# A change to a kernel

A Trainium2 kernel in Tile for eight cores. Each change is traced through the code before it is run; then its result is given, and at the end why.

## The inputs

From the reference program:

~~~python
kernel_name = 'mk_adj_resnorm_d2_adj_r2_7364a3'
~~~

The reference program's inputs, by name, type and shape, before any split over the cores:

~~~text
x: bfloat16 [16, 512, 512]
adj: bfloat16 [16, 512, 512]
L0_gnn_Wq: bfloat16 [512, 512]
L0_gnn_Wk: bfloat16 [512, 512]
L0_gnn_Wv: bfloat16 [512, 512]
L0_gnn_Wo: bfloat16 [512, 512]
L1_gnn_router_w: bfloat16 [512, 4]
L1_gnn_router_b: bfloat16 [4]
L1_gnn_expert_w: bfloat16 [4, 512, 512]
L1_gnn_bn_gamma: bfloat16 [4, 512]
L1_gnn_bn_beta: bfloat16 [4, 512]
~~~

## The kernel

This version passes the check below.

~~~python
import concourse.bass as bass
import concourse.replica_groups as rg
from concourse import mybir
from concourse.libnrt import PhysicalAddress
from concourse.masks import make_identity
AF = mybir.ActivationFunctionType
ALU = mybir.AluOpType
AX = mybir.AxisListType
F32 = mybir.dt.float32
BF = mybir.dt.bfloat16
I32 = mybir.dt.int32
ENG = mybir.EngineType
NB = 2
D = 512
C = 4
H = 16
SCALE = 512 ** -0.5
EPS = 1e-5
ALL = ("core_a", "core_b", "hbm")
def input_shard_spec():
    return {"x": (ALL, None, None), "adj": (ALL, None, None)}
def _phys(logical):
    return PhysicalAddress.from_phys(rg.logical_to_physical_core_id(logical, 0))
def _mask(a, b):
    return rg.get_dma_mask_from_physical(a.phys, b.phys)
def kernel(tc, ins, outs):
    nc = tc.nc
    out = outs[0]
    x, adj = ins["x"], ins["adj"]
    PS = bass.MemoryType.PSUM
    from contextlib import ExitStack
    with ExitStack() as st:
        const = st.enter_context(tc.tile_pool(name="const", bufs=1))
        big = st.enter_context(tc.tile_pool(name="big", bufs=1))
        work = st.enter_context(tc.tile_pool(name="work", bufs=6))
        small = st.enter_context(tc.tile_pool(name="small", bufs=8))
        psS = st.enter_context(tc.tile_pool(name="psS", bufs=3, space=PS))
        psM = st.enter_context(tc.tile_pool(name="psM", bufs=2, space=PS))
        nc.scalar.preload_act_table_set("natural_log_exp_and_others")
        def nat(ap):
            return ap.rearrange("(c p) d -> p c d", p=128)
        xn = [big.tile([128, C, D], BF, name=f"xn{b}") for b in range(NB)]
        an = [big.tile([128, C, D], BF, name=f"an{b}", tag=f"an{b}") for b in range(NB)]
        wn = {k: big.tile([128, C, D], BF, name=f"wn_{k}", tag=f"wn_{k}") for k in "qkvo"}
        Wd = {k: nat(ins["L0_gnn_W" + k][:, :]) for k in "qkvo"}
        nc.sync.dma_start(out=xn[0][:], in_=nat(x[0]))
        for k in "qk":
            nc.sync.dma_start(out=wn[k][:, 0:1, :], in_=Wd[k][:, 0:1, :])
        nc.sync.dma_start(out=an[0][:], in_=nat(adj[0]))
        for k in "qk":
            nc.sync.dma_start(out=wn[k][:, 1:C, :], in_=Wd[k][:, 1:C, :])
        nc.sync.dma_start(out=wn["v"][:], in_=Wd["v"])
        nc.sync.dma_start(out=xn[1][:], in_=nat(x[1]))
        nc.sync.dma_start(out=an[1][:], in_=nat(adj[1]))
        nc.sync.dma_start(out=wn["o"][:], in_=Wd["o"])
        ident = const.tile([128, 128], BF, name="ident")
        make_identity(nc, ident[:])
        ones = const.tile([128, D], BF, name="ones")
        nc.vector.memset(ones[:], 1.0)
        rw = const.tile([128, C, 4], BF, name="rw")
        rb = const.tile([128, 4], BF, name="rb")
        gb = const.tile([8, D], BF, name="gb")
        nc.sync.dma_start(out=rw[:], in_=ins["L1_gnn_router_w"].rearrange("(c p) e -> p c e", p=128))
        nc.sync.dma_start(
            out=rb[:], in_=ins["L1_gnn_router_b"].rearrange("(o e) -> o e", o=1).broadcast_to([128, 4]))
        nc.sync.dma_start(out=gb[0:4, :], in_=ins["L1_gnn_bn_gamma"][:, :])
        nc.sync.dma_start(out=gb[4:8, :], in_=ins["L1_gnn_bn_beta"][:, :])
        iota = const.tile([128, 4], F32, name="iota")
        for e in range(4):
            nc.vector.memset(iota[:, e:e + 1], float(e))
        WT = {k: const.tile([128, C, D], BF, name=f"WT_{k}") for k in "qkvo"}
        gbT = const.tile([128, C, 8], F32, name="gbT")
        xT = [big.tile([128, C, D], BF, name=f"xT{b}", tag=f"xT{b}") for b in range(NB)]
        aT = [big.tile([128, C, D], BF, name=f"aT{b}") for b in range(NB)]
        E = [big.tile([128, C, D], BF, name=f"E{b}", tag=f"E{b}") for b in range(NB)]
        QT = [big.tile([128, C, D], BF, name=f"QT{b}", tag=f"QT{b}") for b in range(NB)]
        KT = [big.tile([128, C, D], BF, name=f"KT{b}", tag=f"KT{b}") for b in range(NB)]
        V = [big.tile([128, C, H, 33], BF, name=f"V{b}") for b in range(NB)]
        on = [big.tile([128, C, D], BF, name=f"on{b}", tag="wn_" + "vo"[b]) for b in range(NB)]
        rall = [const.tile([128, C, C, 4], F32, name=f"rall{b}") for b in range(NB)]
        for b in range(NB):
            nc.gpsimd.memset(V[b][:, :, :, 32:33], 1.0)
        oT = [big.tile([128, C, D], BF, name=f"oT{b}") for b in range(NB)]
        x1 = [big.tile([128, C, D], BF, name=f"x1_{b}", tag=f"QT{b}") for b in range(NB)]
        YT = [big.tile([128, C, D], BF, name=f"YT{b}", tag=f"xT{b}") for b in range(NB)]
        gT = [big.tile([128, C, D], BF, name=f"gT{b}", tag=f"an{b}") for b in range(NB)]
        We = [big.tile([128, C, D], BF, name=f"We{b}", tag="wn_" + "qk"[b]) for b in range(NB)]
        NST = 32
        stat = const.tile([128, NST], F32, name="stat")
        nc.vector.memset(stat[:], 0.0)
        oneh = [const.tile([128, 4], F32, name=f"oneh{b}") for b in range(NB)]
        eps = const.tile([128, 1], F32, name="eps")
        nc.vector.memset(eps[:], EPS)
        ones_f = const.tile([128, 128], F32, name="ones_f")
        nc.vector.memset(ones_f[:], 1.0)
        warm = psM.tile([128, D], F32, name="warm", tag="mm")
        for _ in range(9):
            nc.tensor.matmul(warm[:], ones[:, 0:128], ones[:], start=True, stop=True)
        mode = ["S"]
        post = ["v"]
        rot = [0]
        def bank(shape, dt, name):
            rot[0] += 1
            if mode[0] == "S" and rot[0] % 4:
                return psS.tile(shape, dt, name=name, tag="S")
            return psM.tile(shape, dt, name=name, tag="mm")
        def copy(eng, out, in_):
            if eng == "a":
                nc.scalar.copy(out=out, in_=in_)
            else:
                nc.vector.tensor_copy(out=out, in_=in_)
        def t_x(b, kc, eng="v"):
            tp = bank([128, D], BF, "tp")
            for c in range(C):
                nc.tensor.transpose(tp[:, c * 128:(c + 1) * 128], xn[b][:, c, kc * 128:(kc + 1) * 128], ident[:])
            copy(eng, xT[b][:, kc, :], tp[:])
        def t_adj(b, kc):
            tp = bank([128, D], BF, "tp")
            for c in range(C):
                nc.tensor.transpose(tp[:, c * 128:(c + 1) * 128], an[b][:, c, kc * 128:(kc + 1) * 128], ident[:])
            nc.vector.tensor_copy(out=aT[b][:, kc, :], in_=tp[:])
            nc.scalar.activation(E[b][:, kc, :], aT[b][:, kc, :], AF.Exp, scale=2.0)
        def t_w(k, c, eng="v"):
            tp = bank([128, C, 128], BF, "tp")
            for kc in range(C):
                nc.tensor.transpose(tp[:, kc, :], wn[k][:, c, kc * 128:(kc + 1) * 128], ident[:])
            copy(eng, WT[k][:, :, c * 128:(c + 1) * 128], tp[:])
        def p_T(dst, w, b, g, eng="v"):
            ps = bank([128, D], F32, "pj")
            for kc in range(C):
                nc.tensor.matmul(ps[:], WT[w][:, kc, g * 128:(g + 1) * 128], xT[b][:, kc, :],
                                 start=kc == 0, stop=kc == C - 1)
            copy(eng, dst[:, g, :], ps[:])
        def p_V(b, mc):
            ps = bank([128, D], F32, "pj")
            for kc in range(C):
                nc.tensor.matmul(ps[:], xT[b][:, kc, mc * 128:(mc + 1) * 128], WT["v"][:, kc, :],
                                 start=kc == 0, stop=kc == C - 1)
            copy("v", V[b][:, mc, :, 0:32], ps[:].rearrange("p (h d) -> p h d", d=32))
        cnt = [0]
        S_of, P_of = {}, {}
        def emit_S(u):
            b, g, mc = u
            S_of[u] = [psS.tile([128, 2, D], F32, name="S", tag="S") for _ in range(2)]
            for j in range(4):
                nc.tensor.matmul(S_of[u][j // 2][:, j % 2, :], KT[b][32 * j:32 * j + 32, g, mc * 128:(mc + 1) * 128],
                                 QT[b][32 * j:32 * j + 32, g, :], start=True, stop=True, tile_position=(32 * j, 0))
        def emit_exp(u):
            P_of[u] = work.tile([128, C, D], BF, name="P", bufs=7)
            for hf in range(2):
                nc.scalar.activation(P_of[u][:, 2 * hf:2 * hf + 2, :], S_of[u][hf][:], AF.Exp, scale=SCALE)
            del S_of[u]
        def emit_mult(u, hf):
            b, g, mc = u
            np_ = 1 + (mc + 1) % 2
            for eng, j0, j1 in ([(nc.vector, 2, 4)] if hf else [(nc.gpsimd, 0, np_), (nc.vector, np_, 2)]):
                if j0 == j1:
                    continue
                ebc = E[b][:, mc, :].rearrange("p (o n) -> p o n", o=1).broadcast_to([128, j1 - j0, D])
                eng.tensor_tensor(out=P_of[u][:, j0:j1, :], in0=P_of[u][:, j0:j1, :], in1=ebc, op=ALU.mult)
        def emit_PV(b, g, np_):
            os_ps = psM.tile([128, 2, 4, 33], F32, name="os_ps", tag="mm")
            for i in range(2):
                for j in range(4):
                    n0 = (2 * np_ + i) * 128
                    for mc in range(C):
                        nc.tensor.matmul(os_ps[:, i, j, :], P_of[(b, g, mc)][:, j, n0:n0 + 128],
                                         V[b][:, mc, 4 * g + j, :], start=mc == 0, stop=mc == C - 1)
            r = rall[b][:, g, 2 * np_:2 * np_ + 2, :]
            nc.vector.reciprocal(out=r, in_=os_ps[:, :, :, 32])
            nc.vector.tensor_tensor(
                out=on[b][:, 2 * np_:2 * np_ + 2, g * 128:(g + 1) * 128].rearrange("p c (h d) -> p c h d", d=32),
                in0=os_ps[:, :, :, 0:32],
                in1=r.rearrange("p c (h o) -> p c h o", o=1).broadcast_to([128, 2, 4, 32]), op=ALU.mult)
        def t_o(b, g):
            tp = bank([128, D], BF, "tp")
            for c in range(C):
                nc.tensor.transpose(tp[:, c * 128:(c + 1) * 128], on[b][:, c, g * 128:(g + 1) * 128], ident[:])
            copy("v", oT[b][:, g, :], tp[:])
        def ln_bn(src):
            s6 = small.tile([128, 6], F32, name="s6")
            nc.vector.bn_stats(out=s6[:], in_=src)
            mv = small.tile([128, 2], F32, name="mv")
            nc.vector.bn_aggr(out=mv[:], in_=s6[:])
            return mv
        def ln_rs(mv):
            r = small.tile([128, 1], F32, name="rs")
            nc.scalar.activation(r[:], mv[:, 1:2], AF.Ln, bias=eps[:])
            nc.scalar.activation(r[:], r[:], AF.Exp, scale=-0.5)
            return mv, r
        def ln_stats(src):
            return ln_rs(ln_bn(src))
        def ln_apply(dst, src, mvr):
            mv, r = mvr
            nc.vector.tensor_scalar(out=dst, in0=src, scalar1=mv[:, 0:1], scalar2=r[:], op0=ALU.subtract,
                                    op1=ALU.mult)
        z_of = {}
        def oproj(b, c):
            ps = bank([128, D], F32, "z")
            direct = post[0] == "a"
            if direct:
                nc.tensor.matmul(ps[:], ident[:], xn[b][:, c, :], start=True, stop=False)
            for g in range(C):
                nc.tensor.matmul(ps[:], oT[b][:, g, c * 128:(c + 1) * 128], WT["o"][:, g, :],
                                 start=g == 0 and not direct, stop=g == C - 1)
            if direct:
                z_of[b, c] = ps, ln_bn(ps[:])
            else:
                z = work.tile([128, D], BF, name="z", bufs=4)
                nc.vector.tensor_tensor(out=z[:], in0=ps[:], in1=xn[b][:, c, :], op=ALU.add)
                z_of[b, c] = z, ln_bn(z[:])
        def x1_rs(b, c):
            z, mv = z_of[b, c]
            z_of[b, c] = z, ln_rs(mv)
        def ln_apply_act(dst, src, mvr):
            mv, r = mvr
            nm = small.tile([128, 1], F32, name="nm")
            nc.vector.scalar_tensor_tensor(out=nm[:], in0=mv[:, 0:1], scalar=-1.0, in1=r[:], op0=ALU.mult,
                                           op1=ALU.mult)
            nc.scalar.activation(dst, src, AF.Identity, scale=r[:], bias=nm[:])
        def x1_apply(b, c):
            z, mvr = z_of.pop((b, c))
            (ln_apply_act if post[0] == "a" else ln_apply)(x1[b][:, c, :], z[:], mvr)
        def router(b):
            xm_ps = bank([128, C], F32, "xm_ps")
            for kc in range(C):
                for c in range(C):
                    nc.tensor.matmul(xm_ps[:, kc:kc + 1], x1[b][:, c, kc * 128:(kc + 1) * 128], ones[:, 0:1],
                                     start=c == 0, stop=c == C - 1)
            xm = small.tile([128, C], F32, name="xm")
            nc.vector.tensor_scalar(out=xm[:], in0=xm_ps[:], scalar1=1.0 / 512, scalar2=None, op0=ALU.mult)
            xr = small.tile([128, C, 4], F32, name="xr", bufs=2)
            nc.vector.tensor_tensor(out=xr[:], in0=rw[:],
                                    in1=xm[:].rearrange("p (c o) -> p c o", o=1).broadcast_to([128, C, 4]),
                                    op=ALU.mult)
            xs = small.tile([128, 4], F32, name="xs")
            nc.vector.tensor_reduce(out=xs[:], in_=xr[:].rearrange("p c e -> p e c"), axis=AX.X, op=ALU.add)
            return xs
        def router2(b, xs):
            sc_ps = bank([128, 4], F32, "sc_ps")
            nc.tensor.matmul(sc_ps[:], ones_f[:], xs[:], start=True, stop=True)
            sc = small.tile([128, 4], F32, name="sc")
            nc.vector.tensor_tensor(out=sc[:], in0=sc_ps[:], in1=rb[:], op=ALU.add)
            mx = small.tile([128, 1], F32, name="mx")
            nc.vector.tensor_reduce(out=mx[:], in_=sc[:], axis=AX.X, op=ALU.max)
            lt = small.tile([128, 4], F32, name="lt")
            nc.vector.tensor_scalar(out=lt[:], in0=sc[:], scalar1=mx[:], scalar2=100.0, op0=ALU.is_lt, op1=ALU.mult)
            nc.vector.tensor_tensor(out=lt[:], in0=lt[:], in1=iota[:], op=ALU.add)
            idx = stat[:, 16 + b:17 + b]
            nc.vector.tensor_reduce(out=idx, in_=lt[:], axis=AX.X, op=ALU.min)
            nc.vector.tensor_scalar(out=oneh[b][:], in0=iota[:], scalar1=idx, scalar2=None, op0=ALU.is_equal)
            ii = small.tile([1, 1], I32, name="ii")
            nc.vector.tensor_copy(out=ii[:], in_=stat[0:1, 16 + b:17 + b])
            rv = nc.sync.value_load(ii[0:1, 0:1], min_val=0, max_val=3)
            src = ins["L1_gnn_expert_w"].rearrange("e (c p) k -> p e c k", p=128)
            nc.sync.dma_start(out=We[b][:], in_=src[:, bass.ds(rv, 1), :, :].rearrange("p o c k -> p (o c) k"))
        def y_mm(b, kc):
            ps = bank([128, D], F32, "y")
            for c in range(C):
                nc.tensor.matmul(ps[:], x1[b][:, c, kc * 128:(kc + 1) * 128], aT[b][:, c, :],
                                 start=c == 0, stop=c == C - 1)
            copy(post[0], YT[b][:, kc, :], ps[:])
        def yw(b, k):
            ps = bank([128, D], F32, "yw")
            for dc in range(C):
                nc.tensor.matmul(ps[:], We[b][:, dc, k * 128:(k + 1) * 128], YT[b][:, dc, :],
                                 start=dc == 0, stop=dc == C - 1)
            s6 = small.tile([128, 6], F32, name="s6")
            nc.vector.bn_stats(out=s6[:], in_=ps[:])
            mv = small.tile([128, 2], F32, name="mv")
            nc.vector.bn_aggr(out=mv[:], in_=s6[:])
            o = b * 8 + k
            nc.vector.tensor_copy(out=stat[:, o:o + 1], in_=mv[:, 0:1])
            nc.vector.scalar_tensor_tensor(out=stat[:, o + 4:o + 5], in0=mv[:, 0:1], scalar=mv[:, 0:1],
                                           in1=mv[:, 1:2], op0=ALU.mult, op1=ALU.add)
            copy(post[0], gT[b][:, k, :], ps[:])
        def t_gb():
            tpg = bank([128, C, 8], BF, "tpg")
            for kc in range(C):
                nc.tensor.transpose(tpg[:, kc, :], gb[:, kc * 128:(kc + 1) * 128], ident[0:8, 0:8])
            nc.vector.tensor_copy(out=gbT[:], in_=tpg[:])
        jobs, chain = [], []
        done_at = {}
        def job(due, cost, fn, *a):
            jobs.append((due, cost, fn, a))
        def link(name, cost, deps, fn, *a):
            chain.append((name, cost, deps, fn, a))
        def next_link(slot):
            for n, (name, cost, deps, fn, a) in enumerate(chain):
                if all(d in done_at and slot >= done_at[d] + gap for d, gap in deps):
                    del chain[n]
                    fn(*a)
                    done_at[name] = slot
                    return cost
            return None
        def pour(slot, budget):
            while budget > 0:
                cost = next_link(slot)
                if cost is None:
                    if not jobs:
                        break
                    _, cost, fn, a = jobs.pop(0)
                    fn(*a)
                budget -= cost
            return budget
        def pour_due(due):
            while any(d <= due for d, *_ in jobs):
                _, _, fn, a = jobs.pop(0)
                fn(*a)
        TC, MC = 0.35, 1.06
        QKV = {"q": QT, "k": KT}
        job(0, TC, t_adj, 0, 0)
        job(1, TC, t_adj, 0, 1)
        for k in "qk":
            job(2, TC, t_w, k, 1)
        job(3, MC, p_T, QT[0], "q", 0, 1)
        job(2, TC, t_adj, 0, 2)
        job(3, MC, p_T, KT[0], "k", 0, 1)
        job(3, TC, t_adj, 0, 3)
        for c in range(C):
            job(4, TC, t_w, "v", c)
        for mc in range(C):
            if mc < 2:
                job(4, TC, t_w, "qk"[mc], 2)
            job(4, MC, p_V, 0, mc)
        for i, k in enumerate("qk"):
            job(5, MC, p_T, QKV[k][0], k, 0, 2)
            job(9, TC, t_w, k, 3)
        for i, k in enumerate("qk"):
            job(9, MC, p_T, QKV[k][0], k, 0, 3)
            job(12, TC, t_x, 1, 2 * i)
            job(12, TC, t_x, 1, 2 * i + 1)
        for i, k in enumerate("qk"):
            job(13, MC, p_T, QKV[k][1], k, 1, 0)
            job(14 + i, TC, t_adj, 1, i)
        for i in range(C):
            job(19, MC, p_V, 1, i)
            if i < 2:
                job(16 + i, TC, t_adj, 1, 2 + i)
            job(19, TC, t_w, "o", i)
        for g in range(1, C):
            for k in "qk":
                job(13 + 4 * g, MC, p_T, QKV[k][1], k, 1, g)
        job(99, 0.1, t_gb)
        xs_of = {}
        def r1(b):
            xs_of[b] = router(b)
        def r2(b):
            router2(b, xs_of[b])
        for c in range(C):
            link(f"o{c}", MC, [("t3", 1)], oproj, 0, c)
            link(f"rs{c}", 0, [(f"o{c}", 1)], x1_rs, 0, c)
            link(f"ap{c}", 0, [(f"rs{c}", 1)], x1_apply, 0, c)
        link("r1", 0.6, [(f"ap{c}", 1) for c in range(C)], r1, 0)
        for kc in range(C):
            link(f"y{kc}", MC, [("r1", 0)], y_mm, 0, kc)
        chain.insert(-3, ("r2", 0.1, [("r1", 1)], r2, (0,)))
        for k in range(C):
            link(f"yw{k}", MC, [("r2", 2)] + [(f"y{kc}", 1) for kc in range(C)], yw, 0, k)
        chain.sort(key=lambda l: l[1])
        units = [(b, g, mc) for b in range(NB) for g in range(C) for mc in range(C)]
        with tc.manual_schedule(engines={ENG.PE, ENG.Activation, ENG.DVE, ENG.Pool}):
            for kc in range(C):
                t_x(0, kc, "av"[kc % 2])
            for k in "qk":
                t_w(k, 0, "a" if k == "q" else "v")
            p_T(QT[0], "q", 0, 0, "a")
            p_T(KT[0], "k", 0, 0, "v")
            mode[0] = "M"
            emit_S(units[0])
            emit_exp(units[0])
            pv = []
            credit = 0.0
            held = []
            for i, u in enumerate(units):
                b, g, mc = u
                pour_due(i)
                if i + 1 < len(units):
                    emit_S(units[i + 1])
                    emit_exp(units[i + 1])
                emit_mult(u, 0)
                credit = min(credit, 0) + 1.75
                jobs[0:0] = held
                held = []
                if pv:
                    credit = pour(i, credit - 1.2) + 1.2
                    emit_mult(u, 1)
                    pb, pg, ph = pv.pop(0)
                    emit_PV(pb, pg, ph)
                    credit -= 0.8
                    if ph == 1:
                        held = [(99, TC, t_o, (pb, pg))]
                        if pb == 0 and pg == C - 1:
                            done_at["t3"] = i + 1
                    credit = pour(i, credit)
                else:
                    credit = pour(i, credit - 0.8) + 0.8
                    emit_mult(u, 1)
                    credit = pour(i, credit)
                if mc == C - 1:
                    pv += [(b, g, 0), (b, g, 1)]
        with tc.manual_schedule(engines={ENG.PE}):
            mode[0] = "S"
            post[0] = "a"
            jobs[0:0] = held
            slot = len(units)
            for pb, pg, ph in pv:
                emit_PV(pb, pg, ph)
                pour(slot, MC)
                slot += 1
            t_o(1, C - 1)
            pour(slot, MC)
            b = 1
            for c in range(C):
                slot += 1
                oproj(b, c)
                x1_rs(b, c)
                x1_apply(b, c)
                pour(slot, MC)
            while jobs or chain:
                slot += 1
                pour(slot, MC)
            r1(b)
            y_mm(b, 0)
            r2(b)
            for kc in range(1, C):
                y_mm(b, kc)
            for k in range(C):
                yw(b, k)
        groups = [list(range(8))]
        every = const.tile([128, 8, NST], F32, name="every")
        with tc.collective(replica_groups=groups, shared_outs=[every[:]], sems=1) as cc:
            inc = cc.remote_dma_broadcast_einops(every[:], stat[:], remote_sem=cc.sems[0],
                                                 repeat="R p f -> S p R f")
            cc.wait_inc(cc.sems[0], inc, acquire=[every[:]])
        ab = [small.tile([128, 2, C], F32, name=f"ab{b}") for b in range(NB)]
        for b in range(NB):
            ga = small.tile([128, C, 4], F32, name="ga")
            gsel = small.tile([128, 2, C], F32, name="gsel")
            ohb = oneh[b][:].rearrange("p (o e) -> p o e", o=1).broadcast_to([128, C, 4])
            for t in range(2):
                nc.vector.tensor_tensor(out=ga[:], in0=gbT[:, :, 4 * t:4 * t + 4], in1=ohb, op=ALU.mult)
                nc.vector.tensor_reduce(out=gsel[:, t, :], in_=ga[:], axis=AX.X, op=ALU.add)
            w = small.tile([128, 8, 2], F32, name="w")
            nc.vector.tensor_scalar(out=w[:], in0=every[:, :, 16:18], scalar1=stat[:, 16 + b:17 + b], scalar2=None,
                                    op0=ALU.is_equal)
            wc = small.tile([128, 1], F32, name="wc")
            nc.vector.tensor_reduce(out=wc[:], in_=w[:], axis=AX.XY, op=ALU.add)
            nc.vector.tensor_scalar(out=wc[:], in0=wc[:], scalar1=1.0, scalar2=None, op0=ALU.max)
            nc.vector.reciprocal(out=wc[:], in_=wc[:])
            pr = small.tile([128, 8, 2, 8], F32, name="pr", bufs=1)
            nc.vector.tensor_tensor(
                out=pr[:], in0=every[:, :, 0:16].rearrange("p r (b k) -> p r b k", b=2),
                in1=w[:].rearrange("p r (b o) -> p r b o", o=1).broadcast_to([128, 8, 2, 8]), op=ALU.mult)
            sm = small.tile([128, 8], F32, name="sm")
            nc.vector.tensor_reduce(out=sm[:], in_=pr[:].rearrange("p r b k -> p k (r b)"), axis=AX.X, op=ALU.add)
            nc.vector.tensor_scalar(out=sm[:], in0=sm[:], scalar1=wc[:], scalar2=None, op0=ALU.mult)
            va = small.tile([128, C], F32, name="va")
            nc.vector.tensor_tensor(out=va[:], in0=sm[:, 0:4], in1=sm[:, 0:4], op=ALU.mult)
            nc.vector.tensor_tensor(out=va[:], in0=sm[:, 4:8], in1=va[:], op=ALU.subtract)
            nc.scalar.activation(va[:], va[:], AF.Ln, bias=eps[:])
            nc.scalar.activation(va[:], va[:], AF.Exp, scale=-0.5)
            nc.vector.tensor_tensor(out=ab[b][:, 0, :], in0=va[:], in1=gsel[:, 0, :], op=ALU.mult)
            nc.vector.tensor_tensor(out=va[:], in0=sm[:, 0:4], in1=ab[b][:, 0, :], op=ALU.mult)
            nc.vector.tensor_tensor(out=ab[b][:, 1, :], in0=gsel[:, 1, :], in1=va[:], op=ALU.subtract)
        NCH = 8
        fint = [big.tile([128, C, D], BF, name=f"fin{b}", tag=f"KT{b}") for b in range(NB)]
        fin = [fint[i // C][:, i % C, :] for i in range(NCH)]
        recv = [big.tile([128, 7, D], BF, name=f"recv{i}") for i in range(NCH)]
        for b in range(NB):
            yT = big.tile([128, C, D], BF, name="yT", tag=f"E{b}")
            for n0, n1 in ((0, 128), (128, 512)):
                for k in range(C):
                    nc.scalar.activation(yT[:, k, n0:n1], gT[b][:, k, n0:n1], AF.Relu,
                                         scale=ab[b][:, 0, k:k + 1], bias=ab[b][:, 1, k:k + 1])
            for c in range(C):
                ps = bank([128, D], F32, "z2")
                for k in range(C):
                    nc.tensor.matmul(ps[:, k * 128:(k + 1) * 128], yT[:, k, c * 128:(c + 1) * 128], ident[:],
                                     start=k == 0, stop=False)
                nc.tensor.matmul(ps[:], ident[:], x1[b][:, c, :], start=False, stop=True)
                ln_apply(fin[b * C + c], ps[:], ln_stats(ps[:]))
        ov = out.rearrange("(r b) (c p) d -> b c p r d", b=NB, p=128)
        with tc.collective(replica_groups=groups, shared_outs=[r[:] for r in recv], sems=NCH) as cc:
            for arm in tc.SwitchCoreId([ENG.Pool, ENG.SP], n=128):
                r = arm.logical % 8
                root = arm.logical - r
                dst = _phys(root)
                if r == 0:
                    cc.wait_entry_barrier(synchronizes=[])
                    n_inc = sum(_mask(_phys(root + s), dst).bit_count() for s in range(1, 8))
                    for i in range(NCH):
                        b, c = divmod(i, C)
                        nc.sync.dma_start(out=ov[b, c, :, 0, :], in_=fin[i])
                        cc.wait_inc(cc.sems[i], n_inc, acquire=[recv[i][:]])
                        nc.sync.dma_start(out=ov[b, c, :, 1:8, :], in_=recv[i][:])
                else:
                    for i in range(NCH):
                        cc.remote_dma(recv[i][:, r - 1, :], fin[i], remote_sem=cc.sems[i], pid=dst.pnc,
                                      routing_id=dst.rid, dma_engine_mask=_mask(arm.pa, dst))
~~~

## The check

Each version is built for the chip and then run in the instruction-level simulator with its race detector on. The run must end, and the outputs must be finite and agree with the reference within bounds. A version can fail by a data race, a semaphore race, a deadlock, NaN or inf, wrong values, a read of memory that it has not written, or a refusal by the build. The simulator fills memory that was never written with NaN and refuses most reads of bytes that still belong to an earlier tile. Tile gives a tile its slot at its first write; tiles of one tag take their slots in the order in which the code first writes them, while other ready work may be reordered; a deadlock over slots is found when the kernel is built.

## Change 1, to the kernel above

~~~diff
--- before.py
+++ after.py
@@ -109,34 +109,48 @@
                 nc.scalar.copy(out=out, in_=in_)
             else:
                 nc.vector.tensor_copy(out=out, in_=in_)
+        pending = []
+        def flush():
+            while pending:
+                pending.pop(0)()
+        def run(fn, *a):
+            after = fn(*a)
+            flush()
+            if after is not None:
+                pending.append(after)
+        def now(fn, *a):
+            run(fn, *a)
+            flush()
         def t_x(b, kc, eng="v"):
             tp = bank([128, D], BF, "tp")
             for c in range(C):
                 nc.tensor.transpose(tp[:, c * 128:(c + 1) * 128], xn[b][:, c, kc * 128:(kc + 1) * 128], ident[:])
-            copy(eng, xT[b][:, kc, :], tp[:])
+            return lambda: copy(eng, xT[b][:, kc, :], tp[:])
         def t_adj(b, kc):
             tp = bank([128, D], BF, "tp")
             for c in range(C):
                 nc.tensor.transpose(tp[:, c * 128:(c + 1) * 128], an[b][:, c, kc * 128:(kc + 1) * 128], ident[:])
-            nc.vector.tensor_copy(out=aT[b][:, kc, :], in_=tp[:])
-            nc.scalar.activation(E[b][:, kc, :], aT[b][:, kc, :], AF.Exp, scale=2.0)
+            def after():
+                nc.vector.tensor_copy(out=aT[b][:, kc, :], in_=tp[:])
+                nc.scalar.activation(E[b][:, kc, :], aT[b][:, kc, :], AF.Exp, scale=2.0)
+            return after
         def t_w(k, c, eng="v"):
             tp = bank([128, C, 128], BF, "tp")
             for kc in range(C):
                 nc.tensor.transpose(tp[:, kc, :], wn[k][:, c, kc * 128:(kc + 1) * 128], ident[:])
-            copy(eng, WT[k][:, :, c * 128:(c + 1) * 128], tp[:])
+            return lambda: copy(eng, WT[k][:, :, c * 128:(c + 1) * 128], tp[:])
         def p_T(dst, w, b, g, eng="v"):
             ps = bank([128, D], F32, "pj")
             for kc in range(C):
                 nc.tensor.matmul(ps[:], WT[w][:, kc, g * 128:(g + 1) * 128], xT[b][:, kc, :],
                                  start=kc == 0, stop=kc == C - 1)
-            copy(eng, dst[:, g, :], ps[:])
+            return lambda: copy(eng, dst[:, g, :], ps[:])
         def p_V(b, mc):
             ps = bank([128, D], F32, "pj")
             for kc in range(C):
                 nc.tensor.matmul(ps[:], xT[b][:, kc, mc * 128:(mc + 1) * 128], WT["v"][:, kc, :],
                                  start=kc == 0, stop=kc == C - 1)
-            copy("v", V[b][:, mc, :, 0:32], ps[:].rearrange("p (h d) -> p h d", d=32))
+            return lambda: copy("v", V[b][:, mc, :, 0:32], ps[:].rearrange("p (h d) -> p h d", d=32))
         cnt = [0]
         S_of, P_of = {}, {}
         def emit_S(u):
@@ -166,17 +180,19 @@
                     for mc in range(C):
                         nc.tensor.matmul(os_ps[:, i, j, :], P_of[(b, g, mc)][:, j, n0:n0 + 128],
                                          V[b][:, mc, 4 * g + j, :], start=mc == 0, stop=mc == C - 1)
-            r = rall[b][:, g, 2 * np_:2 * np_ + 2, :]
-            nc.vector.reciprocal(out=r, in_=os_ps[:, :, :, 32])
-            nc.vector.tensor_tensor(
-                out=on[b][:, 2 * np_:2 * np_ + 2, g * 128:(g + 1) * 128].rearrange("p c (h d) -> p c h d", d=32),
-                in0=os_ps[:, :, :, 0:32],
-                in1=r.rearrange("p c (h o) -> p c h o", o=1).broadcast_to([128, 2, 4, 32]), op=ALU.mult)
+            def after():
+                r = rall[b][:, g, 2 * np_:2 * np_ + 2, :]
+                nc.vector.reciprocal(out=r, in_=os_ps[:, :, :, 32])
+                nc.vector.tensor_tensor(
+                    out=on[b][:, 2 * np_:2 * np_ + 2, g * 128:(g + 1) * 128].rearrange("p c (h d) -> p c h d", d=32),
+                    in0=os_ps[:, :, :, 0:32],
+                    in1=r.rearrange("p c (h o) -> p c h o", o=1).broadcast_to([128, 2, 4, 32]), op=ALU.mult)
+            return after
         def t_o(b, g):
             tp = bank([128, D], BF, "tp")
             for c in range(C):
                 nc.tensor.transpose(tp[:, c * 128:(c + 1) * 128], on[b][:, c, g * 128:(g + 1) * 128], ident[:])
-            copy("v", oT[b][:, g, :], tp[:])
+            return lambda: copy("v", oT[b][:, g, :], tp[:])
         def ln_bn(src):
             s6 = small.tile([128, 6], F32, name="s6")
             nc.vector.bn_stats(out=s6[:], in_=src)
@@ -203,12 +219,14 @@
             for g in range(C):
                 nc.tensor.matmul(ps[:], oT[b][:, g, c * 128:(c + 1) * 128], WT["o"][:, g, :],
                                  start=g == 0 and not direct, stop=g == C - 1)
-            if direct:
-                z_of[b, c] = ps, ln_bn(ps[:])
-            else:
-                z = work.tile([128, D], BF, name="z", bufs=4)
-                nc.vector.tensor_tensor(out=z[:], in0=ps[:], in1=xn[b][:, c, :], op=ALU.add)
-                z_of[b, c] = z, ln_bn(z[:])
+            def after():
+                if direct:
+                    z_of[b, c] = ps, ln_bn(ps[:])
+                else:
+                    z = work.tile([128, D], BF, name="z", bufs=4)
+                    nc.vector.tensor_tensor(out=z[:], in0=ps[:], in1=xn[b][:, c, :], op=ALU.add)
+                    z_of[b, c] = z, ln_bn(z[:])
+            return after
         def x1_rs(b, c):
             z, mv = z_of[b, c]
             z_of[b, c] = z, ln_rs(mv)
@@ -259,21 +277,20 @@
             for c in range(C):
                 nc.tensor.matmul(ps[:], x1[b][:, c, kc * 128:(kc + 1) * 128], aT[b][:, c, :],
                                  start=c == 0, stop=c == C - 1)
-            copy(post[0], YT[b][:, kc, :], ps[:])
+            return lambda: copy(post[0], YT[b][:, kc, :], ps[:])
         def yw(b, k):
             ps = bank([128, D], F32, "yw")
             for dc in range(C):
                 nc.tensor.matmul(ps[:], We[b][:, dc, k * 128:(k + 1) * 128], YT[b][:, dc, :],
                                  start=dc == 0, stop=dc == C - 1)
-            s6 = small.tile([128, 6], F32, name="s6")
-            nc.vector.bn_stats(out=s6[:], in_=ps[:])
-            mv = small.tile([128, 2], F32, name="mv")
-            nc.vector.bn_aggr(out=mv[:], in_=s6[:])
-            o = b * 8 + k
-            nc.vector.tensor_copy(out=stat[:, o:o + 1], in_=mv[:, 0:1])
-            nc.vector.scalar_tensor_tensor(out=stat[:, o + 4:o + 5], in0=mv[:, 0:1], scalar=mv[:, 0:1],
-                                           in1=mv[:, 1:2], op0=ALU.mult, op1=ALU.add)
-            copy(post[0], gT[b][:, k, :], ps[:])
+            def after():
+                mv = ln_bn(ps[:])
+                o = b * 8 + k
+                nc.vector.tensor_copy(out=stat[:, o:o + 1], in_=mv[:, 0:1])
+                nc.vector.scalar_tensor_tensor(out=stat[:, o + 4:o + 5], in0=mv[:, 0:1], scalar=mv[:, 0:1],
+                                               in1=mv[:, 1:2], op0=ALU.mult, op1=ALU.add)
+                copy(post[0], gT[b][:, k, :], ps[:])
+            return after
         def t_gb():
             tpg = bank([128, C, 8], BF, "tpg")
             for kc in range(C):
@@ -289,7 +306,7 @@
             for n, (name, cost, deps, fn, a) in enumerate(chain):
                 if all(d in done_at and slot >= done_at[d] + gap for d, gap in deps):
                     del chain[n]
-                    fn(*a)
+                    run(fn, *a)
                     done_at[name] = slot
                     return cost
             return None
@@ -300,13 +317,13 @@
                     if not jobs:
                         break
                     _, cost, fn, a = jobs.pop(0)
-                    fn(*a)
+                    run(fn, *a)
                 budget -= cost
             return budget
         def pour_due(due):
             while any(d <= due for d, *_ in jobs):
                 _, _, fn, a = jobs.pop(0)
-                fn(*a)
+                run(fn, *a)
         TC, MC = 0.35, 1.06
         QKV = {"q": QT, "k": KT}
         job(0, TC, t_adj, 0, 0)
@@ -361,11 +378,11 @@
         units = [(b, g, mc) for b in range(NB) for g in range(C) for mc in range(C)]
         with tc.manual_schedule(engines={ENG.PE, ENG.Activation, ENG.DVE, ENG.Pool}):
             for kc in range(C):
-                t_x(0, kc, "av"[kc % 2])
+                now(t_x, 0, kc, "av"[kc % 2])
             for k in "qk":
-                t_w(k, 0, "a" if k == "q" else "v")
-            p_T(QT[0], "q", 0, 0, "a")
-            p_T(KT[0], "k", 0, 0, "v")
+                now(t_w, k, 0, "a" if k == "q" else "v")
+            now(p_T, QT[0], "q", 0, 0, "a")
+            now(p_T, KT[0], "k", 0, 0, "v")
             mode[0] = "M"
             emit_S(units[0])
             emit_exp(units[0])
@@ -376,8 +393,11 @@
                 b, g, mc = u
                 pour_due(i)
                 if i + 1 < len(units):
+                    if i % 4 == 3:
+                        flush()
                     emit_S(units[i + 1])
                     emit_exp(units[i + 1])
+                flush()
                 emit_mult(u, 0)
                 credit = min(credit, 0) + 1.75
                 jobs[0:0] = held
@@ -386,12 +406,12 @@
                     credit = pour(i, credit - 1.2) + 1.2
                     emit_mult(u, 1)
                     pb, pg, ph = pv.pop(0)
-                    emit_PV(pb, pg, ph)
+                    run(emit_PV, pb, pg, ph)
                     credit -= 0.8
                     if ph == 1:
                         held = [(99, TC, t_o, (pb, pg))]
                         if pb == 0 and pg == C - 1:
-                            done_at["t3"] = i + 1
+                            done_at["t3"] = i + 2
                     credit = pour(i, credit)
                 else:
                     credit = pour(i, credit - 0.8) + 0.8
@@ -399,21 +419,22 @@
                     credit = pour(i, credit)
                 if mc == C - 1:
                     pv += [(b, g, 0), (b, g, 1)]
+            flush()
         with tc.manual_schedule(engines={ENG.PE}):
             mode[0] = "S"
             post[0] = "a"
             jobs[0:0] = held
             slot = len(units)
             for pb, pg, ph in pv:
-                emit_PV(pb, pg, ph)
+                now(emit_PV, pb, pg, ph)
                 pour(slot, MC)
                 slot += 1
-            t_o(1, C - 1)
+            now(t_o, 1, C - 1)
             pour(slot, MC)
             b = 1
             for c in range(C):
                 slot += 1
-                oproj(b, c)
+                now(oproj, b, c)
                 x1_rs(b, c)
                 x1_apply(b, c)
                 pour(slot, MC)
@@ -421,12 +442,12 @@
                 slot += 1
                 pour(slot, MC)
             r1(b)
-            y_mm(b, 0)
+            now(y_mm, b, 0)
             r2(b)
             for kc in range(1, C):
-                y_mm(b, kc)
+                now(y_mm, b, kc)
             for k in range(C):
-                yw(b, k)
+                now(yw, b, k)
         groups = [list(range(8))]
         every = const.tile([128, 8, NST], F32, name="every")
         with tc.collective(replica_groups=groups, shared_outs=[every[:]], sems=1) as cc:
~~~

### Trace

1. The hunks, in the diff's order.
- New `pending`, `flush`, `run`, `now`: `run` calls `fn`, then flushes the previous evacuation, then appends its own.
- `t_x`, `t_adj`, `t_w`, `p_T`, `p_V` return their PSUM-to-SBUF copies (into xT, aT/E, WT, QT/KT, V) as closures.
- `emit_PV`, `t_o`, `oproj`, `y_mm`, `yw` do the same for on, oT, z, YT, gT and stat. `yw` now uses `ln_bn`.
- `next_link`, `pour`, `pour_due` call `run(fn, *a)`.
- The prologue uses `now`. The unit loop flushes at `i % 4 == 3` before `emit_S`, and in every slot before `emit_mult(u, 0)`.
- `done_at["t3"]` moves from `i + 1` to `i + 2`. There is a `flush()` after the loop, and `now` in the tail's direct calls.
- No semaphore, pool, tag or shape changes. The job list is unchanged.

2. PSUM slots. In mode "M" every `bank` comes from psM, tag "mm", 2 buffers. Tile N is pending while job N+1 writes the second slot; `flush()` in `run` then issues copy N, and only afterwards does job N+2 write. Two live tiles suffice. `router` takes one tile beside one pending and reads it inline. Every wait points to an instruction issued earlier, so no slot cycle is visible.

3. Prologue. `now(t_x, ...)`, `now(t_w, ...)` and `now(p_T, ...)` flush at once, so `emit_S(units[0])` reads copied QT and KT. This closes.

4. Units' reads. For `emit_S(units[4])` at i=3, `pour_due(3)` has forced both `p_T` for g=1, and `if i % 4 == 3: flush()` issues their copies. E for unit i is forced by `t_adj` due at i or earlier, and `flush()` precedes `emit_mult(u, 0)`. V of batch 0 is forced at slot 4 (due 4) and flushed before `emit_PV`. These close.

5. Do adjacent jobs depend on each other? `run` issues `fn` before `flush()`, so a job that reads what the job just before it produces is issued ahead of the copy. In list order:
- Wq1, Wk1, Pq1: Wq1's copy is issued while Wk1 runs; Pq1 reads only q. This is fine.
- Wv3, Wq2, V0: v3 is flushed by Wq2. This is fine.
- Wq3, Pk2, Wk3, Pq3, X0, X1, Pk3: each weight has a job between it and its reader.
- X2, X3 (`t_x(1, 2)`, `t_x(1, 3)`), then `p_T(QT[1], "q", 1, 0)`: the reader takes `xT[b][:, kc, :]` for kc 0..3, and X3 writes kc=3. Nothing in the list stands between X3 and this reader.
The dues are 12 and 13, so a slot's `flush()` might still separate them. The credits decide.

6. Credits by hand (TC 0.35, MC 1.06).
- Slot 0: `pour_due` runs A00; credit 1.75. `pour` of 0.95 runs A01, Wq1, Wk1 and leaves -0.10; plus 0.8 is 0.70, which runs Pq1. Credit -0.36.
- Slot 1: 1.39. `pour` of 0.59 runs A02 and Pk1 to -0.82; plus 0.8 is -0.02.
- Slot 2: 1.73. 0.93 runs A03, Wv0, Wv1 to -0.12; 0.68 runs Wv2, Wv3. Credit -0.02.
- Slot 3: 1.73. 0.93 runs Wq2, V0 to -0.48; 0.32 runs Wk2. Credit -0.03. pv gains two entries.
- Slot 4: `pour_due` runs V1, V2, V3. 1.72 less 1.2 is 0.52: Pq2 gives -0.54, so 0.66; the PV cost leaves -0.14.
- Slot 5: `pour_due(5)` pops Wq3 and Pk2. 1.61 less 1.2 is 0.41: Wk3 leaves 0.06, Pq3 gives -1.00, so 0.20; after PV, -0.60. ph is 1, so `held` gets `t_o(0, 0)`.
- Slot 6: 1.15, `t_o` at the front. 0.35 runs `t_o` to about zero. Whether rounding lets X0 into this pour or the next, the slot runs t_o, X0, X1, Pk3: 1.15 - 2.11 = -0.96.
- Slot 7: 0.79. The first `pour` gets -0.01 and runs nothing. The second gets 0.79: X2 leaves 0.44, X3 leaves 0.09, and 0.09 is above zero, so the loop pops `p_T(QT[1], "q", 1, 0)`.

7. Could something come between them in slot 7? `next_link` returns None, since every chain entry rests on "t3" or its successors and "t3" is set only at slot 17. `held` was consumed at slot 6, pv is empty until the end of slot 7, and `pour` itself has no `flush()` before `fn`. So X3's transposes are issued, its closure is pending, and `run(p_T)` issues four matmuls; the one at kc=3 reads `xT[1][:, 3, :]`. Only afterwards does `flush()` issue `copy(eng, xT[b][:, kc, :], tp[:])` for kc=3.

8. Who writes those bytes earlier? xT[1] has tag "xT1" in `big` with one buffer; YT[1] shares the tag but is written far later. X0, X1 and X2 have written kc 0..2 only. The tile therefore owns its slot and the kc=3 quarter has never been written. As the dependency is traced in issue order, the copy is placed after the matmul's read; it cannot rescue it. The read meets the fill of NaN on every schedule.

9. Where the value goes. The accumulation puts NaN across all 512 columns of `ps`, since kc=3 of the contraction is NaN throughout. QT[1][:, 0, :] becomes NaN, then S and its Exp for units 16 to 19, P and PV. The tile is not stale (no earlier owner), so the refusal for another tile's bytes does not apply; what appears is NaN on the way. A simulator report naming the unwritten read instead would be the same event.

10. Remaining places. `t_o(0, 3)` is inserted at slot 18, after that slot's `flush()` has issued on's copy. "t3" at 19 with gap 1 keeps `oproj` to slot 20 or later. `rs{c}` and `yw` have gaps of at least one slot, and each unit slot flushes before pouring. In the tail's `while jobs or chain` loop no flush stands between pours, so a leftover link there could have a similar weakness; how much of the chain remains was not counted. `ln_bn` in `yw` equals the removed lines.

11. Weighing. The fault of steps 6 to 8 is certain and comes first: a matmul reads the unwritten quarter of xT[1], one job too early. The forecast is a failure through NaN from never-written SBUF, with a report of the unwritten read as the near alternative.

Verdict before the run: it produces NaN or inf (chance of passing: 4 in 100).

### Result

The version read memory that it had not written, or went out of bounds.

~~~text
concourse.bass_interp.WorkerFailure: Worker process crashed during simulation: 1 (exit code 1), 2 (exit code 1), 3 (exit code 1), 4 (exit code 1), 5 (exit code 1), 6 (exit code 1), 7 (exit code 1), 8 (exit code 1)
Worker 1 raised RuntimeError: Attempt to read data for sbuf tensor xT1_156 (id: 26) accessed memory that's uninitialized
(The other workers' errors are in this exception's `raised`, and on stderr.)
~~~

## Trying a fix

Steps 7 and 8 found this fault: the message names `xT1_156`, the tile `xT[1]`, as uninitialized when read. A repair needs one job between `t_x(1, 3)` and its reader. The same slip threatens `now` after a pour and the `while jobs or chain` loop.

~~~diff
--- before.py
+++ after.py
@@ -120,4 +120,5 @@
                 pending.append(after)
         def now(fn, *a):
+            flush()
             run(fn, *a)
             flush()
@@ -349,6 +350,6 @@
             job(12, TC, t_x, 1, 2 * i + 1)
         for i, k in enumerate("qk"):
+            job(14 + i, TC, t_adj, 1, i)
             job(13, MC, p_T, QKV[k][1], k, 1, 0)
-            job(14 + i, TC, t_adj, 1, i)
         for i in range(C):
             job(19, MC, p_V, 1, i)
@@ -441,4 +442,5 @@
             while jobs or chain:
                 slot += 1
+                flush()
                 pour(slot, MC)
             r1(b)
~~~

`t_adj(1, 0)` now stands between `t_x(1, 3)` and the first projection, so `run` issues the last xT[1] copy first. Dues are unchanged, and both projections still precede the flush at slot 15. The tail flushes before every dependent slot and direct call. The swap shifts later credits, but dues and chain gaps still force the order. Two pending psM tiles remain the most. A hidden second fault is the main risk. Chance of passing: 88 in 100.

The patched version passed the check.

The run confirms that the patched version passes; it was not run on a chip. The swap cures the fault and keeps the deferral. The added `flush()` calls end the deferral at those points in the tail, and no run tested them alone. "A repair needs one job between": a flush there would serve too. "every dependent slot and direct call": `r1(b)` and `r2(b)` get none, harmlessly. "Two pending psM tiles": two are live, one pending.

## Why change 1 failed

The code decides this: in `run`, `after = fn(*a)` precedes `flush()`, so a reader can be issued ahead of its writer, and no wait can then hold it back. Here `p_T(QT[1], "q", 1, 0)` read `xT[1][:, 3, :]` while the copy of `t_x(1, 3)` was still pending. The passing kernel was safe because `t_x` issued its own copy.

A chip would be harmed (not run): TensorE would stream whatever SBUF holds there, and the wrong sums would be copied from PSUM into QT[1].

The trace in hindsight. The cause was right; the failure kind ranked first was not. Steps 5 to 8 decided it: the adjacency, the credits and the missing flush.

Step 9, "what appears is NaN on the way", is false for this run, as is its account of NaN reaching `ps` and QT[1], and with it step 11's forecast of a failure through NaN: the simulator refused the uninitialised read, so no NaN was reported. Step 9 did name that report as the alternative.

Step 10's tail doubt was left uncounted, and the results do not settle it. The patched version flushes at each slot of the `while jobs or chain` loop, so a copy left pending from an earlier slot is issued before that slot's links.

To carry over. When evacuation copies are deferred behind the next job, walk the real issue order with its credits and its flushes, and check that nothing issued, whether a job, a link or a direct call, reads what a still pending copy writes.
